# Early-image normalisation source, ScalarE evacuation order, and extra TensorE keep-busy matmuls in the fused conv, attention and FFN kernel

A Trainium2 kernel in raw Bass, reviewed for correctness before it was run.

## The reference

~~~python
import numpy as np
import jax
import jax.numpy as jnp
def _softmax(x, axis=-1):
    return jax.nn.softmax(x, axis=axis)
def _gelu(x):
    return jax.nn.gelu(x, approximate=True)
def _silu(x):
    return jax.nn.silu(x)
def _sigmoid(x):
    return jax.nn.sigmoid(x)
def _layernorm(x, axis=-1, eps=1e-05):
    m = jnp.mean(x, axis=axis, keepdims=True)
    v = jnp.var(x, axis=axis, keepdims=True)
    return (x - m) / jnp.sqrt(v + eps)
def _scatter_add(tgt, idx, src, axis=0):
    return tgt.at[idx].add(src)
def _segment_sum(src, seg, n):
    return jax.ops.segment_sum(src, seg, n)
kernel_name = 'mk_conv_attn_hybrid_d2_conv_nchw384_r4_64b4a9'
def setup_inputs(seed: int=0):
    np.random.seed(seed)
    _w = jnp.asarray
    def _rec_inputs():
        import jax
        import jax.numpy as jnp
        _gk = jax.random.key(seed)
        x = 7.572e-06 + 1 * jax.random.normal(jax.random.fold_in(_gk, 1), (32, 96, 28, 28), jnp.float32)
        return x
    x = _rec_inputs()
    def _L0_conv_setup():
        import jax, jax.numpy as jnp
        import numpy as np
        B, C, H, W = (32, 96, 28, 28)
        E, HID, K = (4, 96, 2)
        key = jax.random.key(seed)
        ks = jax.random.split(key, 5)
        x = jax.random.normal(ks[0], (B, C, H, W), jnp.float32)
        gate_w = jax.random.normal(ks[1], (C, E), jnp.float32) * 0.02
        gate_b = jnp.zeros((E,), jnp.float32)
        w1 = jax.random.normal(ks[2], (E, HID, C), jnp.float32) * 0.02
        b1 = jnp.zeros((E, HID), jnp.float32)
        w2 = jax.random.normal(ks[3], (E, C, HID), jnp.float32) * 0.02
        b2 = jnp.zeros((E, C), jnp.float32)
        return {'x': x, 'gate_w': gate_w, 'gate_b': gate_b, 'w1': w1, 'b1': b1, 'w2': w2, 'b2': b2}
    _L0_conv_all = _L0_conv_setup()
    _L0_conv_in = {k: v for k, v in _L0_conv_all.items() if k in ('gate_w', 'gate_b', 'w1', 'b1', 'w2', 'b2')}
    del _L0_conv_all
    def _L1_attn_setup():
        import jax, jax.numpy as jnp
        import numpy as np
        import math
        NUM_HEADS = 12
        LAMBDA_INIT = 0.8 - 0.6 * math.exp(-0.3 * (2 - 1))
        SIGMA = 0.5
        def _feature_map(t):
            return jnp.where(t >= 0, t + 1.0, jnp.exp(t))
        key = jax.random.key(seed)
        ks = jax.random.split(key, 9)
        B_, N, C, H = (512, 16, 96, NUM_HEADS)
        d = C // H
        s = 0.02
        return {'x': jax.random.normal(ks[0], (B_, N, C), dtype=jnp.float32), 'qkv_w': jax.random.normal(ks[1], (C, 3 * C), dtype=jnp.float32) * s, 'qkv_b': jax.random.normal(ks[2], (3 * C,), dtype=jnp.float32) * s, 'proj_w': jax.random.normal(ks[3], (C, C), dtype=jnp.float32) * s, 'proj_b': jax.random.normal(ks[4], (C,), dtype=jnp.float32) * s, 'lambda_k1': jax.random.normal(ks[5], (H, d), dtype=jnp.float32) * 0.1, 'lambda_v1': jax.random.normal(ks[6], (H, d), dtype=jnp.float32) * 0.1, 'lambda_k2': jax.random.normal(ks[7], (H, d), dtype=jnp.float32) * 0.1, 'lambda_v2': jax.random.normal(ks[8], (H, d), dtype=jnp.float32) * 0.1}
    _L1_attn_all = _L1_attn_setup()
    _L1_attn_in = {k: v for k, v in _L1_attn_all.items() if k in ('qkv_w', 'qkv_b', 'proj_w', 'proj_b', 'lambda_k1', 'lambda_v1', 'lambda_k2', 'lambda_v2')}
    del _L1_attn_all
    def _L1_ffn_setup():
        import jax, jax.numpy as jnp
        import numpy as np
        NUM_GROUPS = 5
        EPS = 1e-05
        QB = 128.0
        def _binarize_weights_groupwise(W):
            n_out = W.shape[0]
            gs = n_out // NUM_GROUPS
            Wb = jnp.zeros_like(W)
            for g in range(NUM_GROUPS):
                wg = W[g * gs:(g + 1) * gs]
                z = wg - wg.mean()
                ste = z + jax.lax.stop_gradient(jnp.sign(z) - z)
                Wb = Wb.at[g * gs:(g + 1) * gs].set(ste)
            return Wb
        def _quantize_activations_groupwise(x):
            n = x.shape[0]
            gs = n // NUM_GROUPS
            xq = jnp.zeros_like(x)
            for g in range(NUM_GROUPS):
                ag = x[g * gs:(g + 1) * gs]
                gamma = jnp.max(jnp.abs(ag))
                xq = xq.at[g * gs:(g + 1) * gs].set(jnp.clip(ag * QB / (gamma + EPS), -QB + EPS, QB - EPS))
            return xq
        def _bitlinear(x, W, b):
            Wb = _binarize_weights_groupwise(W)
            y = jnp.einsum('btc,oc->bto', x, Wb) + b
            return _quantize_activations_groupwise(y)
        key = jax.random.key(seed)
        k1, k2, k3, k4, k5 = jax.random.split(key, 5)
        B, T, C = (10, 512, 96)
        H = 4 * C
        lim1 = 1.0 / np.sqrt(C)
        lim2 = 1.0 / np.sqrt(H)
        x = jax.random.normal(k1, (B, T, C), dtype=jnp.float32)
        W1 = jax.random.uniform(k2, (H, C), minval=-lim1, maxval=lim1, dtype=jnp.float32)
        b1 = jax.random.uniform(k3, (H,), minval=-lim1, maxval=lim1, dtype=jnp.float32)
        W2 = jax.random.uniform(k4, (C, H), minval=-lim2, maxval=lim2, dtype=jnp.float32)
        b2 = jax.random.uniform(k5, (C,), minval=-lim2, maxval=lim2, dtype=jnp.float32)
        return {'x': x, 'W1': W1, 'b1': b1, 'W2': W2, 'b2': b2}
    _L1_ffn_all = _L1_ffn_setup()
    _L1_ffn_in = {k: v for k, v in _L1_ffn_all.items() if k in ('W1', 'b1', 'W2', 'b2')}
    del _L1_ffn_all
    return {'x': x, 'L0_conv_gate_w': _L0_conv_in['gate_w'], 'L0_conv_gate_b': _L0_conv_in['gate_b'], 'L0_conv_w1': _L0_conv_in['w1'], 'L0_conv_b1': _L0_conv_in['b1'], 'L0_conv_w2': _L0_conv_in['w2'], 'L0_conv_b2': _L0_conv_in['b2'], 'L1_attn_qkv_w': _L1_attn_in['qkv_w'], 'L1_attn_qkv_b': _L1_attn_in['qkv_b'], 'L1_attn_proj_w': _L1_attn_in['proj_w'], 'L1_attn_proj_b': _L1_attn_in['proj_b'], 'L1_attn_lambda_k1': _L1_attn_in['lambda_k1'], 'L1_attn_lambda_v1': _L1_attn_in['lambda_v1'], 'L1_attn_lambda_k2': _L1_attn_in['lambda_k2'], 'L1_attn_lambda_v2': _L1_attn_in['lambda_v2'], 'L1_ffn_W1': _L1_ffn_in['W1'], 'L1_ffn_b1': _L1_ffn_in['b1'], 'L1_ffn_W2': _L1_ffn_in['W2'], 'L1_ffn_b2': _L1_ffn_in['b2']}
def reference(x, L0_conv_gate_w, L0_conv_gate_b, L0_conv_w1, L0_conv_b1, L0_conv_w2, L0_conv_b2, L1_attn_qkv_w, L1_attn_qkv_b, L1_attn_proj_w, L1_attn_proj_b, L1_attn_lambda_k1, L1_attn_lambda_v1, L1_attn_lambda_k2, L1_attn_lambda_v2, L1_ffn_W1, L1_ffn_b1, L1_ffn_W2, L1_ffn_b2):
    import jax
    import jax.numpy as jnp
    def _L0_conv_ref(x, gate_w, gate_b, w1, b1, w2, b2):
        import jax, jax.numpy as jnp
        import numpy as np
        B, C, H, W = (32, 96, 28, 28)
        E, HID, K = (4, 96, 2)
        b, c, h, w = x.shape
        e = gate_b.shape[0]
        x_flat = x.transpose(0, 2, 3, 1).reshape(-1, c)
        scores = jax.nn.softmax(x_flat @ gate_w + gate_b, -1)
        top_v, top_i = jax.lax.top_k(scores, K)
        top_w = jax.nn.softmax(top_v, -1)
        wmap = top_w.T.reshape(K, b, h, w)
        present = (top_i[:, :, None] == jnp.arange(e)[None, None, :]).any(0)
        coef = jnp.einsum('ke,kbhw->ebhw', present.astype(x.dtype), wmap)
        hdn = jax.nn.relu(jnp.einsum('bchw,edc->ebdhw', x, w1) + b1[:, None, :, None, None])
        y = jnp.einsum('ebdhw,eod->ebohw', hdn, w2) + b2[:, None, :, None, None]
        out = jnp.einsum('ebohw,ebhw->bohw', y, coef)
        return out
    def _L1_attn_ref(x, qkv_w, qkv_b, proj_w, proj_b, lambda_k1, lambda_v1, lambda_k2, lambda_v2):
        import jax, jax.numpy as jnp
        import numpy as np
        import math
        NUM_HEADS = 12
        LAMBDA_INIT = 0.8 - 0.6 * math.exp(-0.3 * (2 - 1))
        SIGMA = 0.5
        def _feature_map(t):
            return jnp.where(t >= 0, t + 1.0, jnp.exp(t))
        B_, N, C = x.shape
        H = NUM_HEADS
        d = C // H
        scale = d ** (-0.5)
        qkv = (x @ qkv_w + qkv_b).reshape(B_, N, 3, H, d).transpose(2, 0, 3, 1, 4)
        q, k, v = (qkv[0], qkv[1], qkv[2])
        q = q * scale
        lam1 = jnp.exp(jnp.sum(lambda_k1 * lambda_v1, axis=-1))
        lam2 = jnp.exp(jnp.sum(lambda_k2 * lambda_v2, axis=-1))
        lambda_full = lam1 - lam2 + LAMBDA_INIT
        fk = _feature_map(jnp.swapaxes(k, -1, -2))
        fv = _feature_map(v)
        idx = jnp.arange(d, dtype=jnp.float32)
        gauss = jnp.exp(-(idx[:, None] - idx[None, :]) ** 2 / (2.0 * SIGMA ** 2))
        A = jnp.einsum('bhdn,bhne->bhde', fk, fv) * gauss
        attn = A - lambda_full[None, :, None, None] * A
        out = jnp.einsum('bhnd,bhde->bhne', q, attn)
        out = jnp.swapaxes(out, 1, 2).reshape(B_, N, C)
        return out @ proj_w + proj_b
    def _L1_ffn_ref(x, W1, b1, W2, b2):
        import jax, jax.numpy as jnp
        import numpy as np
        NUM_GROUPS = 5
        EPS = 1e-05
        QB = 128.0
        def _binarize_weights_groupwise(W):
            n_out = W.shape[0]
            gs = n_out // NUM_GROUPS
            Wb = jnp.zeros_like(W)
            for g in range(NUM_GROUPS):
                wg = W[g * gs:(g + 1) * gs]
                z = wg - wg.mean()
                ste = z + jax.lax.stop_gradient(jnp.sign(z) - z)
                Wb = Wb.at[g * gs:(g + 1) * gs].set(ste)
            return Wb
        def _quantize_activations_groupwise(x):
            n = x.shape[0]
            gs = n // NUM_GROUPS
            xq = jnp.zeros_like(x)
            for g in range(NUM_GROUPS):
                ag = x[g * gs:(g + 1) * gs]
                gamma = jnp.max(jnp.abs(ag))
                xq = xq.at[g * gs:(g + 1) * gs].set(jnp.clip(ag * QB / (gamma + EPS), -QB + EPS, QB - EPS))
            return xq
        def _bitlinear(x, W, b):
            Wb = _binarize_weights_groupwise(W)
            y = jnp.einsum('btc,oc->bto', x, Wb) + b
            return _quantize_activations_groupwise(y)
        h = _bitlinear(x, W1, b1)
        h = jax.nn.gelu(h, approximate=False)
        out = _bitlinear(h, W2, b2)
        return out
    def _gn(v, G=32, eps=1e-05):
        B_, C_, H_, W_ = v.shape
        g = v.reshape(B_, G, C_ // G, H_, W_)
        m = jnp.mean(g, axis=(2, 3, 4), keepdims=True)
        s = jnp.var(g, axis=(2, 3, 4), keepdims=True)
        return ((g - m) / jnp.sqrt(s + eps)).reshape(v.shape)
    def _ln_c(v, eps=1e-06):
        m = jnp.mean(v, axis=1, keepdims=True)
        s = jnp.var(v, axis=1, keepdims=True)
        return (v - m) / jnp.sqrt(s + eps)
    def _ln_t(v, eps=1e-05):
        m = jnp.mean(v, axis=-1, keepdims=True)
        s = jnp.var(v, axis=-1, keepdims=True)
        return (v - m) / jnp.sqrt(s + eps)
    def _to_tokens(v):
        B_, C_, H_, W_ = v.shape
        return v.reshape(B_, C_, H_ * W_).transpose(0, 2, 1)
    def _from_tokens(t, like):
        B_, C_, H_, W_ = like.shape
        return t.transpose(0, 2, 1).reshape(B_, C_, H_, W_)
    x = x + _L0_conv_ref(_gn(x), L0_conv_gate_w, L0_conv_gate_b, L0_conv_w1, L0_conv_b1, L0_conv_w2, L0_conv_b2)
    t = _to_tokens(x)
    t = t + _L1_attn_ref(_ln_t(t), L1_attn_qkv_w, L1_attn_qkv_b, L1_attn_proj_w, L1_attn_proj_b, L1_attn_lambda_k1, L1_attn_lambda_v1, L1_attn_lambda_k2, L1_attn_lambda_v2)
    t = t + _L1_ffn_ref(_ln_t(t), L1_ffn_W1, L1_ffn_b1, L1_ffn_W2, L1_ffn_b2)
    x = _from_tokens(t, x)
    return x
_drawn_inputs = setup_inputs
def setup_inputs(seed=0):
    import zlib
    import numpy as np
    out = dict(_drawn_inputs(seed))
    spreads = {'L0_conv_gate_b': (0.0, 0.8), 'L0_conv_b1': (0.0, 0.297), 'L0_conv_b2': (0.0, 0.1)}
    factors = {'L0_conv_gate_w': 8.0, 'L1_attn_proj_b': 8.0, 'L1_ffn_b1': 8.0, 'L1_ffn_b2': 8.0}
    for name, (base, spread) in spreads.items():
        noise = np.random.default_rng([zlib.crc32(name.encode()), seed]).standard_normal(out[name].shape)
        drawn = base * np.exp(spread * noise) if base else spread * noise
        out[name] = jnp.asarray(drawn.astype(out[name].dtype))
    for name, factor in factors.items():
        out[name] = (out[name] * factor).astype(out[name].dtype)
    return out
~~~

## The kernel before

This version passed the check below.

Parts that the change does not touch are left out, as marked.

~~~python
from contextlib import ExitStack
import numpy as np
import concourse.bass as bass
from concourse import mybir
ALU = mybir.AluOpType
ACT = mybir.ActivationFunctionType
AX = mybir.AxisListType
F32 = mybir.dt.float32
F16 = mybir.dt.float16
BF16 = mybir.dt.bfloat16
I32 = mybir.dt.int32
P = 128
BATCH, C, HW = 32, 96, 784
HALF = HW // 2
TOK = 112
CHUNKS = HW // TOK
CH_A = 4
E = 4
HID = E * C
TILES = HID // P
HEADS, HD = 12, 8
GN_GROUPS = 32
GN_C = C // GN_GROUPS
UNIT = 4
UNITS = BATCH // UNIT
GATE = 8
GATES = BATCH // GATE
G_COLS = GATE * E
PIECES = [0, 2 * TOK, 4 * TOK, 5 * TOK]
PIECE = 2 * TOK
ROWS = len(PIECES) * G_COLS
PAIRS = [(a, b) for a in range(E) for b in range(a + 1, E)]
SIDE = ROWS // 2
PAIR_ROWS = SIDE // E * len(PAIRS)
ZW = 2 * G_COLS - E
QGROUPS = 5
QB = BATCH // QGROUPS
QIMAGES = QGROUPS * QB
W1_GS = HID // QGROUPS
W2_GS = C // QGROUPS
QMAX = 128.0
Q_EPS = 1e-5
Q_CLIP = float(np.float32(QMAX - Q_EPS))
GN_EPS = 1e-5
LN_EPS = 1e-5
LAMBDA_INIT = 0.8 - 0.6 * float(np.exp(-0.3))
SIGMA = 0.5
F32_EXPONENT = 0x7F800000
W1_TINY = 1e-30
PARTS = 3
B_ROWS = PARTS * E
# ... lines 52 to 93 left out
def build(nc, x, gate_w, gate_b, w1, b1, w2, b2, qkv_w, qkv_b, proj_w, proj_b,
          lk1, lv1, lk2, lv2, W1, fb1, W2, fb2, consts, out):
    with ExitStack() as ctx:
        def sb(name, shape, dt=F32):
            return ctx.enter_context(nc.sbuf_tensor(name, shape, dt))
        def sem(name):
            return ctx.enter_context(nc.semaphore(name))
        ctx.enter_context(nc.allow_non_contiguous_dma(reason="small parameter columns"))
        ctx.enter_context(nc.allow_low_precision(reason="float32 carried as exact parts"))
        S = [ctx.enter_context(nc.psum_tensor(f"slot{k}", [P, 2, 512], F32)) for k in range(4)]
# ... lines 104 to 180 left out
        NG = CHUNKS * 2 * GATE
# ... lines 182 to 207 left out
        R = sb("R", [C + 1, C])
# ... lines 209 to 211 left out
        SPLIT = TILES - 1
# ... lines 213 to 233 left out
        X_PIECES = list(range(0, BATCH - UNIT + 1, UNIT)) + [BATCH - 2, BATCH]
# ... lines 235 to 354 left out
        FIRST, LAST = 4, BATCH
        N_GATE_PARAMS = 3
        TWO_ONES = float(np.frombuffer(np.array([1.0, 1.0], np.float16).tobytes(), np.float32)[0])
        N_PARAMS = 15
        CONSTS_SET = (ones_ready, 10)
        def piece_of(b):
            return max(n for n, first in enumerate(X_PIECES) if first <= b)
        def act_image(u):
            return 0 if u == UNITS - 1 else UNIT - 1
        @block.sync
        def _(sp):
            def load_x(n):
                b, e = X_PIECES[n:n + 2]
                sp.dma_start(x_all[:, b:e, :], x_bcn[b:e].rearrange("b c n -> c b n")).then_inc(x_loaded[n], 16)
            AHEAD = X_PIECES.index(3 * UNIT)
            for n in range(AHEAD):
# ... lines 371 to 388 left out
            for r in range(2):
                sp.dma_start(xs[r][:, :], x_bcn[r]).then_inc(xs_loaded[r], 16)
            def load_next(m, r):
                sp.wait_ge(t1_ready, 2 * m + r + 1)
                sp.dma_start(xs[r][:, :], x_bcn[2 * m + r + 2]).then_inc(xs_loaded[r], 16)
            def store_last(m, r):
                i = 2 * m + r
                sp.wait_ge(t2_ready, i)
                sp.dma_start(out_bcn[i - 1], t2T[1 - r][:, :]).then_inc(t2T_stored[1 - r], 16)
            for m in range(FIRST // 2):
                for r in range(2):
                    load_next(m, r)
                    if m + r > 0:
                        store_last(m, r)
            with sp.Fori(FIRST // 2, LAST // 2 - 1) as m:
                for r in range(2):
                    load_next(m, r)
# ... lines 406 to 418 left out
            FINISHED = (QIMAGES - QB) // 2
# ... lines 420 to 426 left out
            sp.dma_start(t2_tail[:, 0:QB, :],
                         out_bcn[QIMAGES - QB:QIMAGES].rearrange("b c n -> c b n")).then_inc(tail_loaded, 16)
            with sp.Fori(QB // 2, FINISHED - 1) as m:
                pair_c(m)
            for r in range(2):
                store_c(2 * (FINISHED - 1) + r, r)
            for j in range(QB):
                sp.wait_ge(tail_ready, j + 1)
                sp.dma_start(out_bcn[QIMAGES - QB + j], t2_tail[:, j, :]).then_inc(tail_stored[j % 2], 16)
            for r in range(2):
                sp.wait_ge(tail_stored[r], 16 * (QB // 2))
                sp.wait_ge(o_stored[r], 16 * FINISHED)
        @block.gpsimd
        def _(pool):
# ... lines 441 to 453 left out
            def gn_power(u):
                b0 = u * UNIT
                scale, shift = gn_scale[:, b0:b0 + UNIT], gn_shift[:, b0:b0 + UNIT]
                gwv = gw[:, :].rearrange("p (a e) -> p a e", a=1).to_broadcast([C, UNIT, E])
                def each(v):
                    return v.rearrange("p (n a) -> p n a", a=1).to_broadcast([C, UNIT, E])
                pool.wait_ge(gn_var_ready, u + 1)
                nc.gpsimd.tensor_tensor(scale, gn_var[:, u, :], pow_half[0:C, 0:UNIT],
                                        ALU.pow).then_inc(gn_rstd, 1)
                pool.wait_ge(gn_rstd, u + 1)
                if u >= 2:
                    pool.wait_ge(unit_gated, u - 1)
                nc.gpsimd.tensor_tensor(zg[:, u % 2, :, G_COLS - E:G_COLS], gwv, each(scale),
                                        ALU.mult).then_inc(gn_coef, 1)
                pool.wait_ge(gn_nmean_ready, u + 1)
                nc.gpsimd.tensor_tensor(shift, gn_nmean[:, u, :], scale, ALU.mult).then_inc(gn_shifted, 1)
                pool.wait_ge(gn_shifted, u + 1)
                g, j0 = b0 // GATE, b0 % GATE * E
# ... lines 472 to 489 left out
            def xn_rest(r, i):
                pool.wait_ge(xn_hi_ready, i + 1)
                nc.gpsimd.tensor_tensor(xn_lo[r][:, :], xn[r][:, :], xn_hi[r][:, :],
                                        ALU.subtract).then_inc(xn_lo_ready, 1)
            gn_power(0)
# ... lines 495 to 514 left out
            def step(m, r, next_=True):
                i = 2 * m + r
                if next_:
                    pool.wait_ge(xh1_ready, i)
                    xn_rest(1 - r, i + 1)
                if not isinstance(i, int) or i >= 2:
                    rstd(1, i - 2)
                rstd(0, i)
# ... lines 523 to 530 left out
        def _(act):
# ... lines 532 to 537 left out
            act.dma_start(projb[0:1, :], proj_b.rearrange("(a n) -> a n", a=1)).then_inc(projb_loaded, 16)
            act.dma_start(big[C:C + PARTS, 0:QIMAGES, 0, :].bitcast(F32),
                          two_ones[:, :].rearrange("p (a n) -> p a n", a=1).to_broadcast(
                              [PARTS, QIMAGES, HALF])).then_inc(bigones_ready, 16)
            def statistics(u):
                j = act_image(u)
                act.wait_ge(x_loaded[piece_of(u * UNIT + j)], 16)
                image = x_all[:, u * UNIT + j, :]
                wait_count(act, act_moment, 2 * (u - 1))
                nc.scalar.activation(spare, image, ACT.Identity, scale=-1.0 / (HW * np.sqrt(HW)),
                                     accum_out=gn_nm[:, u:u + 1]).then_inc(act_moment, 1)
                wait_count(act, gn_group, u - 1)
                act.wait_ge(act_moment, 2 * u - 1)
                nc.scalar.activation(spare, image, ACT.Square, scale=1.0 / np.sqrt(HW), bias=gn_nm[:, u:u + 1],
                                     accum_out=gn_mv[:, u % 2, j, 1:2]).then_inc(act_moment, 1)
                nc.scalar.activation(gn_mv[:, u % 2, j, 0:1], gn_nm[:, u:u + 1], ACT.Copy,
                                     scale=-float(np.sqrt(HW))).then_inc(act_mv_ready, 1)
            def squares(u):
                act.wait_ge(gn_group, u + 1)
                nc.scalar.activation(gn_sq[:, u % 2, :], S[0][0:C, u % 2, 16:16 + UNIT],
                                     ACT.Square).then_inc(gn_sq_ready, 1)
                act.wait_ge(gn_between, u + 1)
                nc.scalar.activation(gn_var[:, u, :], S[0][0:C, u % 2, 1:2 * UNIT:2], ACT.Identity,
                                     bias=gn_eps[:, :]).then_inc(gn_var_ready, 1)
                nc.scalar.activation(gn_nmean[:, u, :], S[0][0:C, u % 2, 0:2 * UNIT:2], ACT.Copy,
                                     scale=-1.0).then_inc(gn_nmean_ready, 1)
            def logit_rows(g):
                act.wait_ge(lbias_sum, g + 1)
                nc.scalar.copy(lbias[:, g:g + 1], S[0][0:ROWS, 1, 24:25]).then_inc(lbias_ready, 1)
                act.wait_ge(unit_gated, 2 * g + 2)
                act.wait_ge(lbias_ready, g + 1)
                nc.scalar.activation(lrow[g][:, :], S[1][0:ROWS, g % 2, 0:PIECE], ACT.Identity,
                                     bias=lbias[:, g:g + 1]).then_inc(lrow_ready, 1)
            def gate_exps(g, n):
# ... lines 572 to 574 left out
            def norm_first(i):
                act.wait_ge(gn_shifted, 1)
                nc.scalar.activation(xn[i][:, :], x_all[:, i, :], ACT.Identity, scale=gn_scale[:, i:i + 1],
                                     bias=gn_shift[:, i:i + 1]).then_inc(xn_ready, 1)
                act.wait_ge(xn_ready, i + 1)
                nc.scalar.copy(xn_hi[i][:, :], xn[i][:, :]).then_inc(xn_hi_ready, 1)
            squares(0)
            statistics(1)
            norm_first(0)
            squares(1)
            norm_first(1)
            statistics(2)
            logit_rows(0)
            squares(2)
            statistics(3)
            act.wait_ge(params_loaded, 16 * N_PARAMS)
            act.wait_ge(w1_inverse, 1)
            for t in range(TILES):
                ins = nc.scalar.activation(w1_raw[:, t, :], w1_raw[:, t, :], ACT.Copy, scale=w1_inv[:, t:t + 1])
            ins.then_inc(w1_scaled, 1)
            squares(3)
            statistics(4)
            logit_rows(1)
            squares(4)
            statistics(5)
            act.wait_ge(setup_T, 1)
            nc.scalar.activation(lam_e[:, 0:2], S[2][0:C, 0, 400:402], ACT.Exp).then_inc(lam_exp, 1)
            nc.scalar.copy(w1_hi[:, :], S[2][0:C, 0, 0:HID]).then_inc(w1_hi_ready, 1)
            nc.scalar.activation(wqT[:, :], S[2][0:C, 1, HID:HID + C + 1], ACT.Copy, scale=float(HD) ** -0.5)
            nc.scalar.copy(w2T[:, :, :], S[2][:, 1, 0:TILES * C].rearrange("p (t c) -> p t c", c=C)).then_inc(
                setup_copied, 1)
            squares(5)
            statistics(6)
            logit_rows(2)
            squares(6)
            statistics(7)
            act.wait_ge(wmean_ready, 1)
            for g in range(QGROUPS):
                cols = slice(g * W1_GS, (g + 1) * W1_GS)
                nc.scalar.activation(W1b[0:C, cols], S[3][0:C, 0, cols], ACT.Sign, bias=wmean[0:C, 0, g:g + 1])
            squares(7)
            gate_exps(0, 0)
            for g in range(QGROUPS):
                cols = slice(g * W2_GS, (g + 1) * W2_GS)
                ins = nc.scalar.activation(
                    W2b[:, :, cols], S[3][:, 1, 0:TILES * C].rearrange("p (t c) -> p t c", c=C)[:, :, cols],
                    ACT.Sign, bias=wmean[:, 1, g:g + 1])
            ins.then_inc(signs_ready, 1)
            logit_rows(3)
            def norm_image(m, r, i):
                act.wait_ge(xs_loaded[r], 16 * (m + 1))
                if isinstance(i, int):
                    wait_count(act, z_ready, 3 * (i - 1))
                    wait_count(act, xn_lo_ready, i - 1)
                else:
                    wait_apart(act, z_ready, 3 * (i - 1), act_passed)
                    wait_apart(act, xn_lo_ready, i - 1, act_passed)
                nc.scalar.activation(xn[r][:, :], xs[r][:, :], ACT.Identity, scale=gn_scale[:, bass.ds(i, 1)],
                                     bias=gn_shift[:, bass.ds(i, 1)]).then_inc(xn_ready, 1)
                wait_apart(act, xn_ready, i + 1, act_passed)
                nc.scalar.copy(xn_hi[r][:, :], xn[r][:, :]).then_inc(xn_hi_ready, 1)
            def channels(dst, k):
                return (dst.rearrange("p (j t) -> p j t", t=TOK),
                        flat(k)[0:C, 0:CHUNKS * P].rearrange("p (j t) -> p j t", t=P)[:, :, 0:TOK])
            def tokens(dst, k, done):
                nc.scalar.copy(dst[:, :, :], chunks(k, CHUNKS, P, C)).then_inc(done, 1)
            def step(m, r, experts=True, attend=True, ffn=True, next_=True, between=False):
                i = 2 * m + r
                def relu(t, n):
                    act.wait_ge(z_ready, 3 * i + n + 1)
                    nc.scalar.activation(hT[:, t, :].rearrange("p (a n) -> p a n", a=2),
                                         halves(t, P),
                                         ACT.Relu, scale=w1_unit[:, t:t + 1],
                                         bias=b1c[:, t:t + 1]).then_inc(h_ready, 1)
                def exp_kv(q, k, j0, n):
                    act.wait_ge(kv_ready, 2 * (i - 1) + q + 1)
                    nc.scalar.activation(ekv[:, j0:j0 + n, :], chunks(k, n, 256, 2 * C), ACT.Exp,
                                         bias=minus_one[:, :]).then_inc(e_ready, 1)
                if between:
                    for n, t in enumerate((0, 2, 1)):
                        relu(t, n)
                        if n == 0:
                            gate_exps(0, 1)
                elif experts:
                    relu(0, 0)
                    relu(1, 1)
                if ffn:
                    act.wait_ge(tok2_in_psum, i - 1)
                    tokens(tok2, 3, tok2_ready)
                if experts and not between:
                    relu(2, 2)
                if attend:
                    act.wait_ge(x1T_ready, i)
                    nc.scalar.copy(*channels(xh1T[0:C, :], 0)).then_inc(xh1T_ready, 1)
                    exp_kv(0, 3, 0, CH_A)
                if attend:
                    exp_kv(1, 0, CH_A, CHUNKS - CH_A)
                if ffn:
                    wait_apart(act, x2p_ready, i - 1, act_passed)
                    nc.scalar.copy(*channels(big[0:C, i - 2, 0, :], 2)).then_inc(hi_ready, 1)
                if experts:
                    act.wait_ge(tok1_in_psum, i + 1)
                    tokens(tok1, 1, tok1_ready)
                if between:
                    act.wait_ge(signs_ready, 1)
                    nc.scalar.copy(W2last[:, :], W2b[:, TILES - 1, :])
                    gate_exps(1, 0)
                if attend:
                    act.wait_ge(stp_ready, i)
                    nc.scalar.copy(St[:, :], S[3][0:C, 1, 0:C + 1]).then_inc(st_ready, 1)
                    act.wait_ge(rp_ready, i)
                    nc.scalar.copy(R[:, :], S[3][0:C + 1, 0, 0:C]).then_inc(r_ready, 1)
                if experts and next_:
                    norm_image(m + 1, r, i + 2)
            step(0, 0, attend=False, ffn=False, between=True)
            for i in range(1, FIRST):
                step(i // 2, i % 2, ffn=i >= 2)
                if i == 2:
                    gate_exps(1, 1)
            with act.Fori(FIRST // 2, LAST // 2 - 1) as m:
                for r in range(2):
                    step(m, r)
            step(LAST // 2 - 1, 0, next_=False)
            step(LAST // 2 - 1, 1, next_=False)
            step(LAST // 2, 0, experts=False, ffn=False)
            def gelu_tile(g, b, t):
                wait_count(act, parts_ready, 3 * b + t - 2)
                wait_apart(act, y1_ready, 3 * b + t + 1, act_passed)
                nc.scalar.activation(gel[:, t, :].rearrange("p (a n) -> p a n", a=2), halves(t, P),
                                     ACT.Gelu, scale=s1[:, bass.ds(g, 1)]).then_inc(gelu_ready, 1)
            def gelu_hi(b, t, r):
                wait_apart(act, gelu_ready, 3 * b + t + 1, act_passed)
                if t == 0:
                    wait_count(act, y2_ready, b - 1)
                    if not isinstance(b, int):
                        act.sem_inc(act_passed, 1)
                nc.scalar.copy(h_hi[r][:, t, :], gel[:, t, :]).then_inc(hi_parts, 1)
            def y2_out(b):
                wait_apart(act, y2_ready, b + 1, act_passed)
                nc.scalar.activation(y2_all[:, b, :].rearrange("p (a n) -> p a n", a=2), halves(3, C),
                                     ACT.Identity, bias=fb2c[:, 0:1]).then_inc(y2_evac, 1)
            def ffn(g, m, started=False):
                for r in range(2):
                    b = 2 * m + r
                    if not (started and r == 0):
                        gelu_tile(g, b, 0)
                    gelu_tile(g, b, 1)
                    gelu_hi(b, 0, r)
                    gelu_tile(g, b, 2)
                    gelu_hi(b, 1, r)
                    if not (isinstance(b, int) and b == 0):
                        y2_out(b - 1)
            nc.scalar.activation(gelu_warm[:, :], minus_one[:, :], ACT.Gelu)
# ... lines 728 to 732 left out
            with act.Fori(1, QGROUPS) as g:
                with act.Fori(0, QB // 2) as q:
                    ffn(g, g * (QB // 2) + q)
            y2_out(QIMAGES - 1)
        @block.tensor
        def _(pe):
# ... lines 739 to 755 left out
            def gate_unit(u):
                g = u // 2
                pe.wait_ge(gn_coef, u + 1)
                if u % 2 == 0 and g >= 2:
                    pe.wait_ge(seen_ready, g - 1)
                for j in range(UNIT):
                    k = u % 2 * UNIT + j
                    o = G_COLS - E - E * k
                    for p, first in enumerate(PIECES):
                        ins = mm(S[1][p * G_COLS:(p + 1) * G_COLS, g % 2, 0:PIECE],
                                 zg[:, u % 2, j, o:o + G_COLS], x_all[:, u * UNIT + j, first:first + PIECE],
                                 start=k == 0, stop=k == GATE - 1, skip_group_check=True)
                ins.then_inc(unit_gated, 1)
# ... lines 769 to 787 left out
            def logit_tokens(g):
                pe.wait_ge(lrow_ready, 2 * g + 2)
                for b in range(2):
                    for c, o, rows in ((0, 0, 3 * G_COLS), (1, 3 * G_COLS, ROWS)):
                        o += 16 * g + b * 7 * G_COLS
                        ins = tr(S[2 + g][0:TOK, g, o:o + rows], lrow[2 * g + b][0:rows, c * TOK:(c + 1) * TOK],
                                 start=b == 0 and c == 0)
                ins.then_inc(ltok_ready, 1)
            def keep_busy(k, bank, n):
                for _ in range(n):
                    mm(S[k][0:TOK, bank, :], ones_b[:, :],
# ... lines 799 to 822 left out
            def unit(u, ahead, inside=None, behind=6):
                if u >= 3 and u % 2 == 1:
                    ranks(u // 2 - 1)
                if u >= 1:
                    wait_count(pe, gn_nmean_ready, u - 1)
                    if ahead:
                        if u % 2 == 1:
                            wait_count(pe, lbias_ready, u // 2)
                        keep_busy(0, u % 2, ahead)
                group_stats(u)
                if u >= 2 and u % 2 == 0:
                    pair_differences(u // 2 - 1)
                group_between(u)
                if inside is not None:
                    inside()
                wait_count(pe, gn_nmean_ready, u)
                if u >= 2 and u % 2 == 0:
                    pe.wait_ge(lbias_ready, u // 2)
                keep_busy(0, (u + 1) % 2, behind)
                gate_unit(u)
            pe.wait_ge(*CONSTS_SET)
            keep_busy(0, 1, 26)
            pe.wait_ge(gate_params, 16 * N_GATE_PARAMS)
            unit(0, 0)
# ... lines 847 to 901 left out
            def step(m, r, experts=True, attend=True, ffn=True, scales=False):
                nonlocal mixed
                i = 2 * m + r
                def kv(q, k, j0, n):
                    for j in range(n):
                        ins = mm(chunks(k, n, 256, 2 * C)[:, j, :], xh1T[:, (j0 + j) * TOK:(j0 + j + 1) * TOK],
                                 qkvw[:, C:3 * C], start=True, stop=True, skip_group_check=True)
                    ins.then_inc(kv_ready, 1)
                first, second = isinstance(i, int) and i == 0, isinstance(i, int) and i == 1
                if first:
                    pe.wait_ge(xn_lo_ready, 1)
                    pe.wait_ge(lbias_ready, GATES)
                    hidden(0, 0, r)
                    pair_differences(GATES - 1)
                    pe.wait_ge(gate_exp_in, 1)
                    hidden(2, 2, r)
                    ranks(GATES - 1)
                    logit_tokens(1)
                    pe.wait_ge(h_ready, 1)
                    keep_busy(0, 0, 4)
                    pe.wait_ge(seen_ready, GATES)
                    hidden(1, 1, r)
                    presences()
                    pe.wait_ge(h_ready, 2)
                    keep_busy(0, 1, 8)
                    weights_flagged()
                    pe.wait_ge(h_ready, 3)
                elif experts:
                    pe.wait_ge(xn_lo_ready, i + 1)
                    wait_count(pe, t1_ready, i)
                    wait_count(pe, ymax_done, 3 * (i - 3) + 1)
                    hidden(0, 0, r)
                    pe.wait_ge(tok1_ready, i)
                    wait_count(pe, ymax_done, 3 * (i - 3) + 2)
                    hidden(1, 1, r)
                if ffn:
                    pe.wait_ge(t2_ready, i - 1)
                    to_tokens(3, t2T[r], tok2_in_psum)
                if experts and not first:
                    wait_count(pe, ymax_done, 3 * (i - 3) + 3)
                    hidden(2, 2, r)
                def x1_to_channels():
                    pe.wait_ge(xh1_ready, i)
                    if not experts:
                        pe.wait_ge(ymax_done, 3 * QIMAGES)
                    to_channels(0, tok1, x1T_ready)
                if experts and not first:
                    pe.wait_ge(h_ready, 3 * i + 1)
                if attend and not second:
                    x1_to_channels()
                if experts:
                    if not first:
                        pe.wait_ge(h_ready, 3 * i + 2)
                    mix(1, 1, 0)
                    mix(1, 1, 1)
                    if not first:
                        pe.wait_ge(h_ready, 3 * i + 3)
                    mix(1, 1, 2).then_inc(y_mixed, 1)
                if second:
                    keep_busy(0, 0, 4)
                    x1_to_channels()
                    pe.wait_ge(gate_exp_in, 3)
                if attend:
                    pe.wait_ge(xh1T_ready, i)
                    if ffn:
                        pe.wait_ge(tok2_ready, i - 1)
                    elif not second:
                        pe.wait_ge(t2_ready, i - 1)
                    kv(0, 3, 0, CH_A)
                if first:
                    pe.wait_ge(parts_ready0, 1)
                    mixed = pe.value_load(differ[0:1, 0:1], min_val=0, max_val=1)
                if experts:
                    with pe.If(mixed):
                        for t in range(TILES):
                            mix(0, 0, t)
                        pe.wait_ge(w0_copied, i + 1)
                        for j in range(CHUNKS):
                            ins = mm(flat(2)[0:C, j * P:j * P + TOK],
                                     w0_image[:, j:j + 1].to_broadcast([TOK, C]), ident[0:TOK, 0:TOK],
                                     start=True, stop=True, skip_group_check=True)
                        ins.then_inc(d_ready, 1)
                        pe.wait_ge(t1_ready, i + 1)
                if attend:
                    kv(1, 0, CH_A, CHUNKS - CH_A)
                if scales:
                    y1_max_row()
                if ffn:
                    pe.wait_ge(xh2_ready, i - 1)
                    to_channels(2, tok2, x2p_ready)
                if experts:
                    pe.wait_ge(t1_ready, i + 1)
                    to_tokens(1, t1cm[r], tok1_in_psum)
                if attend:
                    pe.wait_ge(f_ready, 2 * i)
                    for j in range(CHUNKS):
                        ins = mm(S[3][0:C, 0, 0:C], fkv[:, j, 0:C], fkv[:, j, C:2 * C],
                                 start=j == 0, stop=j == CHUNKS - 1)
                    ins.then_inc(a_ready, 1)
                if scales:
                    y1_max_spread()
                if ffn:
                    pe.wait_ge(hi_ready, i - 1)
                    pe.wait_ge(lo_ready, i - 1)
                    ffn_tile(i - 2, 0, 0).then_inc(y_ready, 1)
                if attend:
                    pe.wait_ge(am_ready, i)
                    mm(S[3][0:C, 1, 0:C + 1], Am[:, :], wqT[:, :], start=True, stop=True).then_inc(stp_ready, 1)
                    mm(S[3][0:C + 1, 0, 0:C], con[0:C, K_LAST:K_LAST + C + 1], projb[:, :],
                       start=True, stop=False)
                if ffn:
                    pe.wait_ge(tok1_ready, i + 1)
                    ffn_tile(i - 2, 1, 1).then_inc(y_ready, 1)
                if scales:
                    pe.wait_ge(s1_ready, 1)
                    ffn_tile(0, 0, 0).then_inc(y1_ready, 1)
                if attend:
                    pe.wait_ge(st_ready, i)
                    mm(S[3][0:C + 1, 0, 0:C], St[:, :], projw[:, :], start=False, stop=True).then_inc(rp_ready, 1)
                if ffn:
                    ffn_tile(i - 2, 2, 2).then_inc(y_ready, 1)
                if attend:
                    pe.wait_ge(r_ready, i)
                    for h in range(2):
                        ins = mm(S[3][0:C, h, 0:HALF], R[:, :], xh1T[:, h * HALF:(h + 1) * HALF],
                                 start=True, stop=True, skip_group_check=True)
                    ins.then_inc(ao_ready, 1)
            mixed = None
            for i in range(FIRST):
                step(i // 2, i % 2, attend=i >= 1, ffn=i >= 2)
            with pe.Fori(FIRST // 2, LAST // 2) as m:
                for r in range(2):
                    step(m, r)
            step(LAST // 2, 0, experts=False, ffn=False, scales=True)
            def ffn_up(b, scale=None, t0=0):
                for t in range(t0, TILES):
                    wait_count(pe, gelu_ready, 3 * b + t - 2)
                    ffn_tile(b, t, t).then_inc(y1_ready, 1)
                    if scale is not None and t == 1:
                        wait_count(pe, y2_evac, b - 1)
                        group_scale_1(scale)
                if scale is not None:
                    group_scale_2(scale)
            def ffn_down(b, r):
                if isinstance(b, int) and b == 0:
                    pe.wait_ge(t2_ready, BATCH)
                wait_count(pe, y2_evac, b)
                for t in range(SPLIT):
                    pe.wait_ge(parts_ready, 3 * b + t + 1)
                    for part, src in enumerate((h_hi[r], h_lo[r])):
                        for h in range(2):
                            mm(S[3][0:C, h, 0:HALF], W2b[:, t, :], src[:, t, h * HALF:(h + 1) * HALF],
                               start=t == 0 and part == 0, stop=False, skip_group_check=True)
                pe.wait_ge(parts_ready, 3 * b + TILES)
                for h in range(2):
# ... lines 1057 to 1062 left out
            def group_scale_2(g):
# ... lines 1064 to 1066 left out
                pe.wait_ge(s2e_ready, g + 1)
            def ffn_pair(m, scale=None, last=False):
                for r in range(2):
                    b = 2 * m + r
                    if not (last and r == 1):
                        ffn_up(b + 1, scale if r == 1 else None)
                    ffn_down(b, r)
            ffn_up(0, t0=1)
# ... lines 1075 to 1077 left out
            with pe.Fori(1, QGROUPS - 1) as g:
                ffn_pair(g * (QB // 2), scale=g - 1)
                with pe.Fori(1, QB // 2) as q:
                    ffn_pair(g * (QB // 2) + q)
            g = QGROUPS - 1
            ffn_pair(g * (QB // 2), scale=g - 1)
            ffn_pair(g * (QB // 2) + 1)
            ffn_pair(g * (QB // 2) + 2, last=True)
# ... lines 1086 to 1088 left out
        def _(dve):
            V = nc.vector
# ... lines 1091 to 1095 left out
            def bn_unit(u, between=None):
                for j in range(UNIT):
                    if u > 0 and j == act_image(u):
                        continue
                    if j == UNIT // 2 and between is not None:
                        between(u // 2 - (2 if between is ranks_seen else 1))
                    dve.wait_ge(x_loaded[piece_of(u * UNIT + j)], 16)
                    for h in range(2):
                        ins = V.bn_stats(gn_st[:, u % 2, j, h, :],
                                         x_all[:, u * UNIT + j, h * HALF:(h + 1) * HALF])
                ins.then_inc(bn_ready, 1)
                wait_count(dve, gn_group, u - 1)
                dve.wait_ge(bn_ready, u + 1)
                for j in range(UNIT):
                    if u > 0 and j == act_image(u):
                        continue
                    ins = V.bn_aggr(gn_mv[:, u % 2, j, :], gn_st[:, u % 2, j, :, :].rearrange("p h k -> p (h k)"))
# ... lines 1113 to 1248 left out
            def absmax(f, t, k):
                dve.wait_ge(y_ready, 3 * f + t + 1)
                V.tensor_reduce(ymax[:, bass.ds(3 * f + t, 1)], halves(k, P), AX.XY, ALU.max,
                                apply_absolute_value=True).then_inc(ymax_done, 1)
            def y1_max():
                dve.wait_ge(ymax_done, 3 * QIMAGES)
                V.tensor_reduce(gmax1[:, :], ymax[:, :].rearrange("p (g n) -> p g n", g=QGROUPS), AX.X,
                                ALU.max).then_inc(gmax_ready, 1)
# ... lines 1257 to 1265 left out
            def tokenwise(view):
                return view.rearrange("p (j t) -> p j t", t=TOK)
            def step(m, r, experts=True, attend=True, ffn=True, scales=False):
                i = 2 * m + r
                a, f = i - 1, i - 2
# ... lines 1271 to 1274 left out
                if scales:
                    y1_max()
                if isinstance(i, int) and i == 0:
                    dve.wait_ge(w0_ready, 1)
                    first_weights_in(1)
# ... lines 1280 to 1284 left out
                if scales:
                    y1_max_diagonal()
                if experts:
                    if isinstance(i, int) and i < 2:
                        dve.wait_ge(xs_loaded[r], 16)
                    with dve.If(mixed):
                        V.tensor_copy(w0_image[:, :], w0[:, bass.ds(i * CHUNKS, CHUNKS)]).then_inc(w0_copied, 1)
                        dve.wait_ge(d_ready, i + 1)
                        V.tensor_copy(tokenwise(tmp),
# ... lines 1294 to 1299 left out
                        dve.wait_ge(tmp_ready, 3 * i + 2)
                        V.tensor_tensor(tmp, tmp, xs[r][:, :], ALU.add).then_inc(tmp_ready, 1)
                        dve.wait_ge(tmp_ready, 3 * i + 3)
                        V.scalar_tensor_tensor(t1cm[r][:, :].rearrange("p (a n) -> p a n", a=2), halves(1, C),
# ... lines 1304 to 1360 left out
            def group_max(g):
                dve.wait_ge(y2max_done, (g + 1) * QB)
                V.tensor_reduce(gmax2[:, :], y2max[:, bass.ds(g * QB, QB)], AX.X, ALU.max).then_inc(g2_ready, 1)
            def group_scale(g):
                dve.wait_ge(g2T, g + 1)
# ... lines 1366 to 1369 left out
                dve.wait_ge(s2e_ready, g + 1)
                V.reciprocal(s2[:, bass.ds(g, 1)], s2e[:, :]).then_inc(s2_ready, 1)
            def clipped(g, m, r):
                b = 2 * m + r
# ... lines 1374 to 1379 left out
                V.scalar_tensor_tensor(t2T[r][:, :], qv[r][:, :], -Q_CLIP, tc_buf[r][:, :],
                                       ALU.max, ALU.add).then_inc(o_ready, 1)
            def ffn_pair(m, g=None, scale=False, first=False):
                for r in range(2):
                    split(m, r)
# ... lines 1385 to 1414 left out
_INS = ['x', 'L0_conv_gate_w', 'L0_conv_gate_b', 'L0_conv_w1', 'L0_conv_b1', 'L0_conv_w2', 'L0_conv_b2',
# ... lines 1416 to 1418 left out
def kernel(**inputs):
# ... lines 1420 to 1423 left out
    for name in _INS:
        a = np.ascontiguousarray(inputs[name])
        arrays[f"in_{name}"] = a
        args.append(nc.dram_tensor(f"in_{name}", a.shape, mybir.dt.from_np(a.dtype), kind="ExternalInput").ap())
    k = shape_constants()
    arrays["shape_consts"] = k
    args.append(nc.dram_tensor("shape_consts", k.shape, F32, kind="ExternalInput").ap())
    args.append(nc.dram_tensor("out", (BATCH, C, 28, 28), F32, kind="ExternalOutput").ap())
# ... lines 1432 to 1435 left out
~~~

## The change

Images 2 and 3 are still resident in `x_all` when they are normalised, so `norm_image` reads them there and no longer makes ScalarE wait for their reload into `xs`. In the steady step, ScalarE evacuates `tok2` before the second expert relu, so that the FFN's token path starts sooner. Extra `keep_busy` matmuls fill TensorE's waits in step 1 and in the closing attention step, to keep its clock warm.

~~~diff
--- before.py
+++ after.py
@@ -621,16 +621,19 @@
                     ACT.Sign, bias=wmean[:, 1, g:g + 1])
             ins.then_inc(signs_ready, 1)
             logit_rows(3)
             def norm_image(m, r, i):
-                act.wait_ge(xs_loaded[r], 16 * (m + 1))
+                resident = isinstance(i, int) and i < FIRST
+                if not resident:
+                    act.wait_ge(xs_loaded[r], 16 * (m + 1))
                 if isinstance(i, int):
                     wait_count(act, z_ready, 3 * (i - 1))
                     wait_count(act, xn_lo_ready, i - 1)
                 else:
                     wait_apart(act, z_ready, 3 * (i - 1), act_passed)
                     wait_apart(act, xn_lo_ready, i - 1, act_passed)
-                nc.scalar.activation(xn[r][:, :], xs[r][:, :], ACT.Identity, scale=gn_scale[:, bass.ds(i, 1)],
+                source = x_all[:, i, :] if resident else xs[r][:, :]
+                nc.scalar.activation(xn[r][:, :], source, ACT.Identity, scale=gn_scale[:, bass.ds(i, 1)],
                                      bias=gn_shift[:, bass.ds(i, 1)]).then_inc(xn_ready, 1)
                 wait_apart(act, xn_ready, i + 1, act_passed)
                 nc.scalar.copy(xn_hi[r][:, :], xn[r][:, :]).then_inc(xn_hi_ready, 1)
             def channels(dst, k):
@@ -656,13 +659,13 @@
                         if n == 0:
                             gate_exps(0, 1)
                 elif experts:
                     relu(0, 0)
-                    relu(1, 1)
                 if ffn:
                     act.wait_ge(tok2_in_psum, i - 1)
                     tokens(tok2, 3, tok2_ready)
                 if experts and not between:
+                    relu(1, 1)
                     relu(2, 2)
                 if attend:
                     act.wait_ge(x1T_ready, i)
                     nc.scalar.copy(*channels(xh1T[0:C, :], 0)).then_inc(xh1T_ready, 1)
@@ -944,10 +947,15 @@
                     pe.wait_ge(xh1_ready, i)
                     if not experts:
                         pe.wait_ge(ymax_done, 3 * QIMAGES)
                     to_channels(0, tok1, x1T_ready)
+                    if not experts:
+                        keep_busy(1, 0, 4)
                 if experts and not first:
                     pe.wait_ge(h_ready, 3 * i + 1)
+                if not experts:
+                    pe.wait_ge(ymax_done, 3 * QIMAGES - 1)
+                    keep_busy(1, 0, 12)
                 if attend and not second:
                     x1_to_channels()
                 if experts:
                     if not first:
@@ -960,8 +968,9 @@
                 if second:
                     keep_busy(0, 0, 4)
                     x1_to_channels()
                     pe.wait_ge(gate_exp_in, 3)
+                    keep_busy(2, 0, 4)
                 if attend:
                     pe.wait_ge(xh1T_ready, i)
                     if ffn:
                         pe.wait_ge(tok2_ready, i - 1)
@@ -985,14 +994,17 @@
                 if attend:
                     kv(1, 0, CH_A, CHUNKS - CH_A)
                 if scales:
                     y1_max_row()
+                    keep_busy(1, 0, 9)
                 if ffn:
                     pe.wait_ge(xh2_ready, i - 1)
                     to_channels(2, tok2, x2p_ready)
                 if experts:
                     pe.wait_ge(t1_ready, i + 1)
                     to_tokens(1, t1cm[r], tok1_in_psum)
+                if second:
+                    keep_busy(2, 0, 3)
                 if attend:
                     pe.wait_ge(f_ready, 2 * i)
                     for j in range(CHUNKS):
                         ins = mm(S[3][0:C, 0, 0:C], fkv[:, j, 0:C], fkv[:, j, C:2 * C],
~~~

## The check

The check is the build for the chip, then a run in the instruction-level simulator with its race detector on. The run must end, and the outputs must be finite and agree with the reference within bounds. The ways it can end:

A. it passes
B. a data race: two accesses to the same memory (SBUF, PSUM or DRAM) that nothing orders, a PSUM bank conflict among them
C. a semaphore race: a wait that different increments can meet, or an increment or clear that is not ordered with a wait and can change what the wait sees
D. deadlock or hang: instructions wait on each other for ever, whether the build finds the cycle, the simulator stops, or the run times out
E. NaN or inf turns up in an output or on the way
F. wrong values: finite, but they differ from the reference by more than the check allows
G. a read of memory that was never written or still holds another tile's data, or an access out of bounds
H. the build refuses the kernel: no space, an operand or instruction that the hardware rules do not allow, or a check of the builder such as low-precision accumulation
I. the chip stops the program with an error

## The review, before the run

**Least trusted: `xs[r]` for images 2 and 3.**

- Writer: SP's `load_next(0, r)` waits `t1_ready >= r + 1`, then starts `xs[r] <- x_bcn[r + 2]` and increments `xs_loaded[r]` to 32. The `t1_ready` wait only stops the load from overwriting image r while VectorE still needs it. It says nothing about completion.
- Readers: before the change there were two. ScalarE's `norm_image(1, r, r + 2)` read `xs[r]` after `act.wait_ge(xs_loaded[r], 16 * (m + 1))`, which is 32. VectorE reads the same buffer for the residual, as in `V.tensor_tensor(tmp, tmp, xs[r][:, :], ALU.add)`.
- VectorE's own wait is `if isinstance(i, int) and i < 2: dve.wait_ge(xs_loaded[r], 16)`. It covers images 0 and 1 only, because `norm_first` takes those from `x_all`.
- From image 2 on, VectorE was ordered through ScalarE: `xs_loaded` wait, `xn_ready`, `xn_hi_ready`, GpSimd's `xn_lo_ready`, PE's `hidden`, relu, mix, then VectorE.

With `resident` true for i = 2 and 3, the first link is gone. No shown engine waits for `xs_loaded[0] >= 32` before VectorE's step 2, or for `xs_loaded[1] >= 32` before step 3. The next wait is ScalarE's 48 for image 4. That load starts only after `t1_ready >= 3`, when VectorE has already finished with image 2.

SP never waits on `xs_loaded` in the lines shown. The store semaphores cannot stand in, since a later DMA's completion does not order an earlier DMA's writes (the Trainium skill, "DMA: Bandwidth & Descriptors"). The image 4 load into `xs[0]` is likewise unordered after the image 2 load.

In simulated time the load probably lands long before step 2, so the values could be right. The race detector should still report the DMA write against the VectorE read. An `xs_loaded` wait hidden in VectorE's omitted lines would close this, and the `i < 2` guard argues against one.

**Checked and judged safe**

- `x_all[:, 2:4]` data: `X_PIECES[0:2]` is 0, 4, so one piece holds images 0 to 3. ScalarE waited `gn_shifted`, which follows VectorE's statistics of that unit.
- `x_all` overwrite: if `big` shares these bytes, `big[0:C, i - 2, 0, :]` reaches image 2 at step 4, well after the read at the end of step 0. The aliasing itself lies in omitted lines.
- Relu move: `tok2` needs `tok2_in_psum`, which PE issues after `hidden(1, 1)` and without waiting for relu 1. There is no cycle. The `h_ready` increments keep their order and stay three per image. Step 0 (`between`) is unchanged, and step 1 still runs all three relus.
- `keep_busy(2, 0, 4)` in step 1: PE has waited `h_ready >= 6`, so relu 2 has finished with slot 2. Image 0's `hidden(2, 2, r)` already overwrote most of the early gate logits there.
- `keep_busy(2, 0, 3)`: it follows `t1_ready >= 2`, so the mixed path's read of slot 2 is over. No FFN uses slot 2 in that step.
- `keep_busy(1, 0, 12)`: the wait is 3 * 30 - 1 = 89, which is image 29 tile 1, the last reader of slot 1. `tok1` was evacuated before `ffn_tile(29, 1, 1)`. The next slot 1 writer is PE itself.
- `keep_busy(1, 0, 9)` after `y1_max_row()`: safe unless that helper's output sits in slot 1 bank 0. The helper is not shown, so this is a smaller doubt, and it too would be a data race.
- Semaphore counts: ScalarE's wait for 48 needs all three loads, and image 6's load needs `t1_ready >= 5`, so no partial sum can satisfy it.
- Numerics: the source is the same float32 image and the formula is unchanged.

Chances: A 9%, B 83%, C 3%, D 1%, E 0.5%, F 2%, G 1%, H 0.4%, I 0.1%.

Forecast: B

## The result

The version failed with a data race.

~~~text
RaceCondition: Single-core race (core 0)
READ(xs0) without proper synchronization with prior op WRITE(xs0) that updates xs_loaded0 to 32, but this READ only waited on xs_loaded0 >= 16. The prior op is SDMA packets on HWDGE queue of SP (qSPDynamicHW) engines 0,1,2,3,4,5,6,7,8,9,10,11,12,13,14,15 (#26 on engine 0).
Prior Instruction I-79 :  SP DMACopy wait:S[t1_ready]>=1 out=[dt.float32@xs0_set:[[784, 96], [1, 784]]] in=[dt.float32@in_x_set+150528:[[784, 96], [1, 784]]] queue=qSPDynamicHW mode=Copy oob_is_err=True cce_op=AluOpType.bypass single_packet=False ant_dge_precooked=True  update:S[xs_loaded0]+=16
Current Instruction I-3386 : DVE TensorScalarPtr wait:S[y_mixed]>=3 out=[dt.float32@t1cm0_set:[[784, 96], [1, 784]]] in=[dt.float32@slot1_set:[[1024, 96], [512, 2], [1, 392]], dt.float32@bias2_set+1:[[2, 96], [1, 1]], dt.float32@xs0_set:[[784, 96], [1, 784]]] op0=AluOpType.add reverse0=False op1=AluOpType.add reverse1=False apply_transpose=False is_tensor_scalar_addr=False is_scalar_tensor_tensor=True is_tensor_tensor_scan=False negate_second_output=False  update:S[t1_ready]++1
~~~

## The repair

A later version passed the same check. Against the failing version:

~~~diff
--- before.py
+++ after.py
@@ -1291,20 +1291,20 @@
                     first_weights_in(1)
                 if ffn:
                     dve.wait_ge(tok2_ready, f + 1)
                     stats(1, tok2, 2 * i - 1)
                 if ffn:
                     apply(1, tok2, tok2, f, xh2_ready)
                 if scales:
                     y1_max_diagonal()
                 if experts:
-                    if isinstance(i, int) and i < 2:
-                        dve.wait_ge(xs_loaded[r], 16)
+                    if isinstance(i, int) and i < FIRST:
+                        dve.wait_ge(xs_loaded[r], 16 * (m + 1))
                     with dve.If(mixed):
                         V.tensor_copy(w0_image[:, :], w0[:, bass.ds(i * CHUNKS, CHUNKS)]).then_inc(w0_copied, 1)
                         dve.wait_ge(d_ready, i + 1)
                         V.tensor_copy(tokenwise(tmp),
                                       flat(2)[0:C, 0:CHUNKS * P].rearrange("p (j t) -> p j t", t=P)[:, :, 0:TOK]
                                       ).then_inc(tmp_ready, 1)
                         dve.wait_ge(tmp_ready, 3 * i + 1)
                         V.scalar_tensor_tensor(tmp.rearrange("p (a n) -> p a n", a=2), halves(0, C), bias2[:, 0:1],
                                                tmp.rearrange("p (a n) -> p a n", a=2),
~~~

## Why

**What was reported.** The prior write is SP's load into `xs0`. Its source is `in_x_set+150528`, and one image is 96 * 784 = 75264 elements, so the offset is image 2. It waits `t1_ready>=1` and brings `xs_loaded0` to 32, which is `load_next(0, 0)`.

The reader is a VectorE scalar-tensor-tensor that writes `t1cm0` and increments `t1_ready`, with inputs slot 1, `bias2` and `xs0`. Its wait is `y_mixed>=3`. PE increments `y_mixed` once per image, by `mix(1, 1, 2).then_inc(y_mixed, 1)`, so 3 means image 2. This is the residual add of step(1, 0).

**Why it was ordered before.** VectorE's own wait was, and still is, `if isinstance(i, int) and i < 2:` with `dve.wait_ge(xs_loaded[r], 16)`. It covers images 0 and 1 only. For image 2 the order came at second hand:
- ScalarE's `act.wait_ge(xs_loaded[r], 16 * (m + 1))` in `norm_image(1, 0, 2)`, that is 32;
- then `xn_ready`, `xn_hi_ready`, GpSimd's `xn_lo_ready`, and PE's `pe.wait_ge(xn_lo_ready, i + 1)`;
- then the hidden tiles, the relus, the mix, and `y_mixed`.

**What broke it.** With `resident` true for images 2 and 3, `norm_image` skips the first link and reads `x_all[:, i, :]`. That is correct for ScalarE's own read. But VectorE still takes its residual from `xs[r]`. The strongest wait behind its read is now the 16 of step 0, as the message says: "this READ only waited on xs_loaded0 >= 16". The load is still issued; only proof of its completion is gone. Image 3 in `xs1` loses the wait on its own load too, but the run stopped at the first race, so no message shows how its read is judged.

**The repair.** Two lines do the work. The guard becomes `i < FIRST`, so images 2 and 3 get a direct wait. The count becomes `16 * (m + 1)`: 16 for images 0 and 1 as before, 32 for images 2 and 3. The second line is needed as much as the first, because waiting for 16 again at image 2 would be met already. The wait stands before `with dve.If(mixed):`, so it covers both branches.

This cures the race: the reader now waits for the full increment of the load it consumes. It also orders the next load, since image 4's `load_next` waits `t1_ready` at 3, which that read produces. From image 4 on, `resident` is false and the old chain holds again.

**What has nothing to do with it.** The repair diff touches neither the moved `relu(1, 1)` nor any added `keep_busy` call, nor the `x_all` source. All stay in the version that passed.

**Not settled.** The message does not say whether the load would in fact have landed before the read, so nothing shows whether the values would have been wrong. The lines of the reading instruction and of `hidden` and `mix` are left out above; the reader is known only from the message.

## On a chip

The hazard is real on a chip: the Trainium skill, "DMA: Bandwidth & Descriptors", says that only the full semaphore increment shows that all the data has landed, and nothing makes VectorE wait for that. A late load would let the residual add take image 0's bytes, or a mixture, with no error. Nothing shown tells how often the load would be that late.

## The review in hindsight

The review was right on letter, buffer, engines and counts. The deciding step was to ask who else had relied on the removed wait: "From image 2 on, VectorE was ordered through ScalarE". It then matched that against the guard `i < 2`, and went on to check that the next `xs_loaded` wait, 48 for image 4, comes too late to help.

One difference, not a fault: as its example of the VectorE read it quoted `V.tensor_tensor(tmp, tmp, xs[r][:, :], ALU.add)`, which sits under `with dve.If(mixed):`. The read reported is a different instruction on the same buffer, a scalar-tensor-tensor that takes slot 1, `bias2` and `xs0`. That line is left out above, and the missing order is the same for both.

Its lesser doubt, `keep_busy(1, 0, 9)` after `y1_max_row()`, came to nothing: the repaired version keeps that call and passes.

## What to carry to other kernels

When a change lets one engine skip a wait because it no longer reads a buffer, list every other reader of that buffer and find each one's own wait. A reader may have been ordered only through the wait that was removed. If the direct wait is restored elsewhere, check its count as well as its presence: a semaphore that keeps counting over reloads of a buffer needs a higher threshold for each load, and an old threshold is already met.
